# A change to a kernel

A Trainium2 kernel in raw Bass. Each change is traced through the code before it is run; then its result is given, and at the end why.

## The inputs

From the reference program:

~~~python
kernel_name = 'mk_sandwich_d1_jaxref_r8_31ab17'
~~~

The reference program's inputs, by name, type and shape:

~~~text
L0_attn_x: float32 [8, 256, 256]
L0_attn_w_qkv: float32 [3072, 256]
L0_attn_w_o: float32 [256, 2048]
L0_attn_qn_g: float32 [128]
L0_attn_qn_b: float32 [128]
L0_attn_kn_g: float32 [128]
L0_attn_kn_b: float32 [128]
L0_ffn_gate_w: float32 [8, 256]
L0_ffn_w_gate: float32 [8, 256, 176]
L0_ffn_w_up: float32 [8, 256, 176]
L0_ffn_w_down: float32 [8, 176, 256]
L0_ffn_shgate_w: float32 [256]
L0_ffn_shw_gate: float32 [256, 352]
L0_ffn_shw_up: float32 [256, 352]
L0_ffn_shw_down: float32 [352, 256]
~~~

## The kernel

This version passes the check below. Parts that the changes do not touch are left out, as marked.

~~~python
from contextlib import ExitStack
import concourse.bass as bass
from concourse import mybir
ALU = mybir.AluOpType
ACT = mybir.ActivationFunctionType
AXX = mybir.AxisListType.X
F32 = mybir.dt.float32
F32R = mybir.dt.float32r
NB = 8
S = 256
HID = 256
H = 16
# ... lines 13 to 20 left out
NT = NB * S // 128
# ... lines 22 to 60 left out
NPAIR = NT // 2
PAIR = {U1 + 3 + p: p for p in range(NPAIR)}
SEND = U1 + 3 + NPAIR + 4
PPE = 5
PSUM = U1 + NT - UFIRST + 1
WOVEN = 129
def item(q):
    return ITEM.get(q, ("", 0))
# ... lines 69 to 84 left out
def program(nc, x_d, wqkv_d, wo_d, gb_d, sw_d, ew_d, cs_d, const_d, route_d, spare_d, out_d):
    with ExitStack() as ctx:
# ... lines 87 to 98 left out
        X = sb("X", [128, NT, HID])
# ... lines 100 to 135 left out
        pT = pb("pT", 512)
# ... lines 137 to 141 left out
        wo_raw = [X[:, 4 + 2 * (i % 6):6 + 2 * (i % 6), :] for i in range(H // 2)]
# ... lines 143 to 195 left out
        yl = [part(stage, 0, 1024), part(stage, 1024, 1024), part(ropes, 0, 1024), part(ropes, 1024, 1024),
              part(ropes, 2048, 1024), part(ropes, 3648, 1024), part(stage, 2048, 1024), part(stage, 3072, 1024)]
        yl = [y.rearrange("p (t c) -> p t c", t=2) for y in yl]
# ... lines 199 to 206 left out
        mv2 = sb("mv2", [128, 4, 2, 2])
        lr2 = sb("lr2", [128, 4, 2])
        nb2 = sb("nb2", [128, 4, 2])
# ... lines 210 to 225 left out
        pair_row = [y[:, :, 0:HID] for y in yl[:PPE]]
        pair_row += [pSum[p][:, :].rearrange("p (t c) -> p t c", t=2) for p in range(NPAIR - PPE)]
# ... lines 228 to 251 left out
        s_shared, s_y, s_fapp = (sem(n) for n in ("s_shared", "s_y", "s_fapp"))
# ... lines 253 to 258 left out
        s_bn2, s_aggr2, s_h2, s_hUlo, s_fsum, s_fres = (
            sem(n) for n in ("s_bn2", "s_aggr2", "s_h2", "s_hUlo", "s_fsum", "s_fres"))
# ... lines 261 to 267 left out
        s_var, s_lr, s_ovar, s_olr, s_var2, s_lr2, s_nb2, s_qvar, s_rs = (
            sem(n) for n in ("s_var", "s_lr", "s_ovar", "s_olr", "s_var2", "s_lr2", "s_nb2", "s_qvar", "s_rs"))
# ... lines 270 to 280 left out
        def root_of(p):
            return p // 2 if p < 6 else p - 3
        def wait_place(e, x):
            if x < 3:
                e.wait_ge(s_qkv, 4 * NG)
            elif x < 7:
# ... lines 287 to 296 left out
        def _(e):
            e.dma_start(X[:, 0:2, :], x_d[:, 0:2, :]).then_inc(s_dx[0], 16)
# ... lines 299 to 305 left out
            e.dma_start(X[:, 2:4, :], x_d[:, 2:4, :]).then_inc(s_dx[1], 16)
            e.dma_start(X[:, 4:16, :], wo_d[:, 0:12 * HID].rearrange("p (h c) -> p h c", c=HID)).then_inc(s_dwo[0], 16)
            e.wait_ge(s_wo, 2)
            e.dma_start(X[:, 4:8, :], wo_d[:, 12 * HID:].rearrange("p (h c) -> p h c", c=HID)).then_inc(s_dwo[1], 16)
            e.wait_ge(s_wo, H // 2)
            for y in range(2, NB // 2 + 1):
                e.dma_start(X[:, 4 * y - 4:4 * y, :], x_d[:, 4 * y - 4:4 * y, :]).then_inc(s_dx[y], 16)
# ... lines 313 to 353 left out
            for p in range(NPAIR):
                if p == 6:
                    e.wait_ge(s_hU, NT)
                e.dma_start(yl[p], ys_d[4 * 128 * p:4 * 128 * (p + 1), :].rearrange(
                    "(t p k) c -> p t (k c)", t=2, k=2)).then_inc(s_dyl[p], 16)
            for p in range(NPAIR - 1):
                e.wait_ge(s_fres, p + 1)
                e.dma_start(out_d[:, 2 * p:2 * p + 2, :], X[:, 2 * p:2 * p + 2, :]).then_inc(s_out, 16)
            for m in (NT - 2, NT - 1):
                e.wait_ge(s_fres, m - NT + NPAIR + 2)
                e.dma_start(out_d[:, m:m + 1, :], X[:, m:m + 1, :]).then_inc(s_out, 16)
            e.wait_ge(s_out, 16 * (NPAIR + 1))
        @block.tensor
        def _(e):
# ... lines 368 to 372 left out
            def ln1_T(b):
# ... lines 374 to 376 left out
                elif b == 1:
# ... lines 378 to 385 left out
            def places(c):
# ... lines 387 to 392 left out
                elif c == 2:
# ... lines 394 to 406 left out
            def qkv(u, y):
# ... lines 408 to 418 left out
                for kk in range(2):
                    if b == 0 and t == 0 and g == 0 and kk == 0:
                        e.wait_ge(s_wqlo_p, 1)
                    elif b == 0 and t == 0:
# ... lines 423 to 474 left out
            def out_proj(n):
# ... lines 476 to 480 left out
                elif h == 0:
# ... lines 482 to 514 left out
            def u_rows(m):
                if m == 0:
                    e.wait_ge(s_logit, NB - 1)
                elif m == 1:
                    e.wait_ge(s_t2, 2 * NU)
                    e.wait_ge(s_v, NU)
                elif m == UFIRST:
                    e.wait_ge(s_uact, UFIRST)
                elif m == UFIRST + 1:
# ... lines 524 to 530 left out
            def u_gate(m):
# ... lines 532 to 534 left out
                elif m == UFIRST:
# ... lines 536 to 543 left out
            def u_up(m):
# ... lines 545 to 547 left out
                elif m != UFIRST:
# ... lines 549 to 618 left out
            def r_down(j):
# ... lines 620 to 622 left out
                elif j == 1:
# ... lines 624 to 629 left out
            def pair_results(p):
                e.wait_ge(s_dyl[p], 16)
                if p == PPE:
                    e.wait_ge(s_y, NRT)
                elif p == PPE + 1:
# ... lines 635 to 637 left out
                e.matmul(pair_row[p], ident, yl[p][:, :, 0:HID], start=True, stop=False, skip_group_check=True)
                e.matmul(pair_row[p], ident, yl[p][:, :, HID:2 * HID], start=False, stop=False, skip_group_check=True)
            def pair_shared(p):
                e.wait_ge(s_shared, 2 * p + 2)
                e.matmul(pair_row[p], ident, shpair[p].rearrange("p (t c) -> p t c", t=2), start=False, stop=True,
                         skip_group_check=True).then_inc(s_psum, 1)
            def ffn(q):
# ... lines 645 to 653 left out
                elif kind == "U":
# ... lines 655 to 657 left out
                if q == PSUM:
                    pair_results(PPE)
# ... lines 660 to 677 left out
                if q == PSUM:
                    pair_shared(PPE)
                    for p in range(PPE + 1, NPAIR):
# ... lines 681 to 815 left out
        def _(e):
# ... lines 817 to 825 left out
            def spread(t, which):
# ... lines 827 to 829 left out
                elif which == "B":
# ... lines 831 to 861 left out
            def soft_exp(n):
                z = n % 4
                e.wait_ge(s_max, n + 1)
                for t in range(2):
                    a = e.activation(P[:, z, span(t)], P[:, z, span(t)], ACT.Exp, bias=nmx[:, z, t:t + 1], scale=-1.0,
# ... lines 867 to 900 left out
            def ln2_apply(b):
                e.wait_ge(s_nb2, b + 1)
                if b == NB - 1:
                    e.wait_ge(s_slots, 1)
                for t in range(2):
                    a = e.activation(rows[:, 2 * b + t, 0:HID], X[:, 2 * b + t, :], ACT.Identity,
                                     bias=nb2[:, b % 4, t:t + 1], scale=lr2[:, b % 4, t:t + 1])
                a.then_inc(s_h2row, 2)
            def ln2_hi(b):
                e.wait_ge(s_ln2T, b + 1)
                e.wait_ge(s_qkv, min(16 * (b + 2), 4 * NG))
                e.activation(hT[:, (b + 1) % 2, 0, :, :], pB[b].rearrange("p (k c) -> p k c", k=2),
                             ACT.Copy).then_inc(s_h2hi, 1)
            def logit_lo(b):
                e.wait_ge(s_logits, b + 1)
                e.activation(L[:, 2 * b:2 * b + 2, :], pL[b][:, :, NR:2 * NR], ACT.Copy).then_inc(s_lglo, 1)
            def u_rows_hi(m):
                e.wait_ge(s_hU, m + 1)
                if m >= 4:
                    e.wait_ge(s_ugate, m - 3)
                    e.wait_ge(s_uup, m - 3)
                else:
                    e.wait_ge(s_score, NHEAD)
                e.activation(h2T[m][:, 0, :, :], pX2[m].rearrange("p (k c) -> p k c", k=2),
                             ACT.Copy).then_inc(s_hUhi, 1)
            def choice(c):
                a, b = CHUNKS[c]
                e.wait_ge(s_gap, c + 1)
                e.activation(rows[:, a:b, WDIFF:WDIFF + 1].rearrange("p t c -> p (t c)"), gap[c], ACT.Tanh,
                             scale=0.5).then_inc(s_wdiff, 1)
            def shared_gate(a, b):
                e.wait_ge(s_logit, b // 2)
                e.activation(sgate[:, a:b], L[:, a:b, NE:NE + 1].rearrange("p t c -> p (t c)"), ACT.Tanh,
                             scale=0.5).then_inc(s_sgate, 1)
            def u_silu(m):
                e.wait_ge(s_ugate, m + 1)
                if m == UFIRST:
                    e.wait_ge(s_ract, NRT)
                if m >= 2:
                    e.wait_ge(s_uact, m - 1)
                e.activation(sgb[m % 2], pG, ACT.Silu).then_inc(s_usilu, 1)
            def u_hi(m):
                e.wait_ge(s_uT, m + 1)
                if m >= 2:
                    e.wait_ge(s_udown, m - 1)
                e.activation(aTs[m % 2][:, 0, :], pAT, ACT.Copy).then_inc(s_uhi, 1)
            def u_out(m):
                e.wait_ge(s_udown, m + 1)
                if m == 0:
                    e.wait_ge(s_qkT, 2 * NU)
                    e.wait_ge(s_shalf, 1)
                elif m == 14:
                    e.wait_ge(s_shalf, 2)
                e.activation(sh[m], pD, ACT.Copy, scale=sgate[:, m:m + 1]).then_inc(s_shared, 1)
            def x_hi(j):
                e.wait_ge(s_xT, j + 1)
                if j >= 2:
                    e.wait_ge(s_rup, j - 1)
                else:
                    e.wait_ge(s_uup, 1)
                e.activation(xT[j % 2][:, 0, :, :], pX.rearrange("p (k c) -> p k c", k=2),
                             ACT.Copy).then_inc(s_xhi, 1)
            def r_silu(j):
                e.wait_ge(s_rup, j + 1)
                if j >= 2:
                    e.wait_ge(s_ract, j - 1)
                else:
                    e.wait_ge(s_uact, UFIRST)
                e.activation(sgb[j % 2][:, 0:HE], pR[j % 2][:, 0:HE], ACT.Silu).then_inc(s_rsilu, 1)
            def r_hi(j):
                e.wait_ge(s_rT, j + 1)
                if j >= 2:
                    e.wait_ge(s_rdown, j - 1)
                e.activation(aTr[j % 2][:, 0, :], pRT, ACT.Copy).then_inc(s_rhi, 1)
            def r_out(j):
                e.wait_ge(s_rdown, j + 1)
                e.wait_ge(s_wsel, j // 4 + 1)
                if j >= YRING:
                    e.wait_ge(*ys_done(j - YRING))
                e.activation(yb[j % YRING], pY[j % 2], ACT.Copy, scale=wsel[:, j % 16:j % 16 + 1]).then_inc(s_y, 1)
            def last_apply(p):
                e.wait_ge(s_nb2, NB + root_of(p) + 1)
                for t in range(2):
# ... lines 984 to 989 stand in the diff
                before2, g = item(q - 2)
                after, k = item(q + 1)
                before3, f3 = item(q - 3)
                if q == U1 - 1:
                    u_rows_hi(UFIRST)
                if q == U1:
                    r_out(f3)
                    r_hi(h)
                    u_silu(i)
                    r_out(g)
                    u_rows_hi(i + 1)
                    r_out(h)
                elif kind == "U":
                    u_silu(i)
                if kind == "U" and after == "U" and q != U1:
                    u_rows_hi(i + 1)
                if before2 == "U" and q > U1:
                    u_out(g)
                if before == "U" and q > U1:
                    u_hi(h)
                if after == "R":
                    x_hi(k)
                if kind == "R":
                    if before3 == "R":
                        r_out(f3)
                    r_silu(i)
                    if before == "R":
                        r_hi(h)
                p = PAIR.get(q - 1, 0)
                if 0 < p < 6 and p % 2 == 1:
                    last_apply(p - 1)
# ... lines 1021 to 1026 stand in the diff
            e.activation(gb[:, 2:4, :], gb[:, 2:4, :], ACT.Copy, scale=float(D) ** -0.5).then_inc(s_gain, 1)
            wq_hi(0, 1)
            wq_mean(1, 0)
            spread(0, "A")
            spread(0, "C")
            for s in range(WOVEN):
                n = s - LS
                tu, tr = divmod(s - 5, 2)
                if QFIRST <= s <= 2 * NU:
                    rope((s - 1) // 2, (s - 1) % 2)
                if is_head(s, 5) and n % 2 == 0:
                    pv_hi((n - 5) // 2)
                if is_head(s, 4):
                    probs_hi(n - 4)
                if s % 16 == 13 and s // 16 + 1 < NB:
                    ln1_hi(s // 16 + 1)
                fb, fs = divmod(s - LATE - 15, 16)
                if 0 <= fb < NB - 2 and fs == 12:
                    ln2_hi(fb)
                if 0 <= fb < NB - 2 and fs == 14:
                    logit_lo(fb)
                if 0 < s < QFIRST:
                    rope((s - 1) // 2, (s - 1) % 2)
                if 0 <= tu < NU:
                    qT_hi(tu, tr)
                if is_head(s, 1):
                    soft_exp(n - 1)
                if is_head(s, 2):
                    soft_norm(n - 2)
                if 0 <= fb < NB and fs == 0:
                    attn_out(fb)
                if 0 <= fb < NB - 2 and fs == 10:
                    ln2_apply(fb)
                if s == 2:
                    wq_mean(1, 1)
                    spread(1, "A")
                    spread(1, "C")
                if s == 3:
                    spread(0, "B")
                    wq_hi(1, 0)
                if s == 4:
                    wq_hi(1, 1)
                    spread(1, "B")
                for g in (2, 3):
                    for kk in range(2):
                        if s == MEAN[g, kk]:
                            wq_mean(g, kk)
                        if s == HI[g, kk]:
                            wq_hi(g, kk)
                if s in WOS:
                    wo_hi(WOS.index(s))
                if s in SWHI:
                    sw_hi(SWHI.index(s))
                if s == COUNT0 + 1:
                    choice(0)
            probs_hi(117)
            sw_hi(2)
            soft_exp(120)
            qT_hi(62, 0)
            soft_norm(119)
            probs_hi(118)
            pv_hi(58)
            soft_norm(120)
            soft_exp(121)
            soft_norm(121)
            probs_hi(119)
            ew_hi(0)
            qT_hi(62, 1)
            soft_exp(122)
            probs_hi(120)
            ln2_apply(6)
            qT_hi(63, 0)
            pv_hi(59)
            ln2_hi(6)
            soft_exp(123)
            qT_hi(63, 1)
            probs_hi(121)
            ew_hi(1)
            soft_exp(124)
            logit_lo(6)
# ... lines 1107 to 1189 left out
        def _(e):
            def ln1_stats(b):
                e.wait_ge(s_dx[b if b < 2 else b // 2 + 1], 16)
                for t in range(2):
                    a = e.bn_stats(st[:, t, :], X[:, 2 * b + t, :])
# ... lines 1195 to 1199 left out
            def ln1_apply(b):
# ... lines 1201 to 1203 left out
                for t in range(2):
                    a = e.tensor_scalar(hrow[:, t, :], X[:, 2 * b + t, :], mv[:, t, 0:1], lr[:, t:t + 1], ALU.subtract,
                                        ALU.mult)
                a.then_inc(s_hrow, 1)
            def ln1_lo(b):
                e.wait_ge(s_hThi, b + 1)
                e.tensor_tensor(hT[:, b % 2, 1, :, :], pA[:, :].rearrange("p (k c) -> p k c", k=2),
                                f(hT[:, b % 2, 0, :, :]), ALU.subtract).then_inc(s_hT, 1)
            def wq_mean0(kk):
                m = wmean[:, 0, 5 * kk:5 * kk + 5]
                e.wait_ge(s_dwq[kk], 16)
                e.tensor_reduce(m, raw_q[0][:, kk, 0:QKW].rearrange("p (h d) -> p h d", h=5), AXX,
                                ALU.add).then_inc(s_wsum, 1)
                e.wait_ge(s_wsum, kk + 1)
                e.tensor_scalar(m, m, 1.0 / D, None, ALU.mult).then_inc(s_wmean_d, 1)
            def wq_centre(g, kk):
# ... lines 1220 to 1224 left out
                e.tensor_tensor(qk, qk, wmean[:, g, 5 * kk:5 * kk + 5].unsqueeze(2).to_broadcast([128, 5, D]),
                                ALU.subtract).then_inc(s_wcen, 1)
            def wq_lo(g, kk):
                e.wait_ge(s_wqhi, 2 * g + kk + 1)
                e.tensor_tensor(WQ[:, g, 1, kk, :], raw_q[g][:, kk, :], f(WQ[:, g, 0, kk, :]),
                                ALU.subtract).then_inc(s_wqlo_d, 1)
            def put(dst, tab, vec, swapped):
                for z in range(2 if swapped else 1):
                    w = D // 2 if swapped else D
                    v = gb[:, vec:vec + 3:2, w * (1 - z) if swapped else 0:][:, :, 0:w]
                    a = e.tensor_tensor(dst[:, 0:2, w * z:w * z + w],
                                        tab[:, w * z:w * z + w].unsqueeze(1).to_broadcast([128, 2, w]), v, ALU.mult)
# ... lines 1237 to 1244 left out
            def rope_end(u):
# ... lines 1246 to 1248 left out
                e.tensor_tensor(t1[:, z3, :], t1[:, z3, :], t2[:, z, :], ALU.add).then_inc(s_rope_d, 1)
                e.wait_ge(s_rope_d, 1)
                e.wait_ge(s_rs, u + 1)
                e.tensor_tensor(v3, v3, rs[:, z, :].unsqueeze(2).to_broadcast([128, 5, D]),
                                ALU.mult).then_inc(s_rope_d, 1)
# ... lines 1254 to 1256 left out
                e.tensor_tensor(v3, v3, TB[:, u % 2, :, :], ALU.add).then_inc(s_rope, 1)
            def place_read(c):
# ... lines 1259 to 1262 left out
                e.tensor_tensor(place[c], pPos[c], ebase.unsqueeze(1).to_broadcast([128, b - a, NE]),
                                ALU.add).then_inc(s_placed, 1)
            def rope(u, y):
# ... lines 1266 to 1273 left out
                e.tensor_tensor(t1[:, z3, h0 * D:h1 * D], pQ[:, h0 * D:h1 * D],
                                TA[:, t, h0:h1, :].rearrange("p h d -> p (h d)"), ALU.mult)
# ... lines 1276 to 1278 left out
                e.tensor_tensor(dst, src[:, :, ::-1, :], tab, ALU.mult).then_inc(s_t2, 1)
                if y == 1:
                    e.tensor_tensor(vh[:, G % 4, t, 1, :], pQ[:, QKW:GW], f(vh[:, G % 4, t, 0, :]),
                                    ALU.subtract).then_inc(s_v, 1)
            def qT_lo(u, r):
# ... lines 1284 to 1287 left out
                e.tensor_tensor(dst[1], pT[:, 0:n * 128].rearrange("p (h c) -> p h c", h=n), f(dst[0]),
                                ALU.subtract).then_inc(s_qT, 1)
            def soft_max(n):
# ... lines 1291 to 1293 left out
                e.tensor_tensor(P[:, z, span(0)], ps[:, 128:256], mask[:, 128:256], ALU.add).then_inc(s_masked, 1)
                e.tensor_tensor_reduce(P[:, z, span(1)], ps[:, 256:512], mask[:, 0:256], -1.0, 3e38, ALU.add, ALU.min,
                                       nmx[:, z, 1:2])
                e.wait_ge(s_masked, n + 1)
                e.tensor_tensor_reduce(P[:, z, span(0)], ps[:, 0:128], P[:, z, span(0)], -1.0, 3e38, ALU.add, ALU.min,
# ... lines 1299 to 1303 left out
            def probs_lo(n):
                e.wait_ge(s_PThi, n + 1)
                e.tensor_tensor(PT[:, 1, n % 2, :], pP[:, 0:384], f(PT[:, 0, n % 2, :]),
                                ALU.subtract).then_inc(s_PT, 1)
            def pv_lo(i):
                e.wait_ge(s_aThi, i + 1)
                e.tensor_tensor(aT[:, 1, :], pA[:, :], f(aT[:, 0, :]), ALU.subtract).then_inc(s_aT, 1)
            def wo_lo(i):
                e.wait_ge(s_wohi, i + 1)
                e.tensor_tensor(WO[:, 1, 2 * i:2 * i + 2, :], wo_raw[i], f(WO[:, 0, 2 * i:2 * i + 2, :]),
                                ALU.subtract).then_inc(s_wo, 1)
# ... lines 1315 to 1323 left out
            def out_scale(b):
                e.wait_ge(s_olr, b + 1)
                for t in range(2):
                    a = e.tensor_scalar(osb[:, t, :], osb[:, t, :], mv[:, 2 + t, 0:1], lr[:, 2 + t:3 + t], ALU.subtract,
                                        ALU.mult)
                a.then_inc(s_oscale, 1)
            def out_add(b):
                e.wait_ge(s_oscale, b + 1)
                e.tensor_tensor(X[:, 2 * b:2 * b + 2, :], X[:, 2 * b:2 * b + 2, :], osb[:, :, :], ALU.add).then_inc(s_res, 1)
            def router_constants():
                e.wait_ge(s_droute, 16)
                e.tensor_scalar(one[:, :], uptri_raw[:, 0:2], 0.0, 1.0, ALU.mult, ALU.add).then_inc(s_ones, 1)
# ... lines 1336 to 1339 left out
                e.tensor_tensor(rw[:, :, 1, :], rw_raw, f(rw[:, :, 0, :]), ALU.subtract).then_inc(s_ones, 1)
            def ew_lo(x):
                e.wait_ge(s_ewhi, x + 1)
                e.tensor_tensor(ew[x][:, ELO:EW], ew_raw[x % 3][:, 0:EB], f(ew[x][:, 0:EB]),
                                ALU.subtract).then_inc(s_ewlo, 1)
            def ew_half(x):
                b = slice(EB, EH)
                e.wait_ge(s_ewhi, x + 1)
                e.tensor_tensor(ew[x][64:128, b], ew_raw[x % 3][64:128, b], f(ew[x][64:128, b]),
                                ALU.subtract).then_inc(s_ewhalf, 1)
            def shared_half(k, a, b):
                e.wait_ge(s_sgate, k + 1)
                e.tensor_scalar(sgate[:, a:b], sgate[:, a:b], 0.5, 0.5, ALU.mult, ALU.add).then_inc(s_shalf, 1)
# ... lines 1353 to 1356 left out
            def norm_aggr(k):
# ... lines 1358 to 1360 left out
                elif k >= 4:
                    e.wait_ge(s_nb2, NB + root_of(k - NB - 4) + 1)
                for t in range(2):
                    a = e.bn_aggr(mv2[:, k % 4, t, :], st2[:, t, :])
                a.then_inc(s_aggr2, 1)
            def ln2_stats(b):
                e.wait_ge(s_res, b + 1)
                if b >= 1:
                    e.wait_ge(s_aggr2, b)
                for t in range(2):
                    a = e.bn_stats(st2[:, t, :], X[:, 2 * b + t, :])
                a.then_inc(s_bn2, 1)
                norm_aggr(b)
            def ln2_lo(b):
                e.wait_ge(s_h2hi, b + 1)
                e.tensor_tensor(hT[:, (b + 1) % 2, 1, :, :], pB[b].rearrange("p (k c) -> p k c", k=2),
                                f(hT[:, (b + 1) % 2, 0, :, :]), ALU.subtract).then_inc(s_h2, 1)
            def logit(b):
                e.wait_ge(s_lglo, b + 1)
                e.tensor_tensor(L[:, 2 * b:2 * b + 2, :], pL[b][:, :, 0:NR], L[:, 2 * b:2 * b + 2, :],
                                ALU.add).then_inc(s_logit, 1)
            def u_rows_lo(m):
                e.wait_ge(s_hUhi, m + 1)
                e.tensor_tensor(h2T[m][:, 1, :, :], pX2[m].rearrange("p (k c) -> p k c", k=2),
                                f(h2T[m][:, 0, :, :]), ALU.subtract).then_inc(s_hUlo, 1)
            def u_act(m):
# ... lines 1387 to 1390 left out
                e.tensor_tensor(actb[m % 2][:, 0:NSH], sgb[m % 2], pU, ALU.mult).then_inc(s_uact, 1)
            def u_lo(m):
                e.wait_ge(s_uhi, m + 1)
                e.tensor_tensor(aTs[m % 2][:, 1, :], pAT, f(aTs[m % 2][:, 0, :]), ALU.subtract).then_inc(s_ulo, 1)
# ... lines 1395 to 1411 left out
            def route_first(c, y):
# ... lines 1413 to 1415 left out
                e.scalar_tensor_tensor(val[c], val[c], -64.0, iota.unsqueeze(1).to_broadcast([128, b - a, NE]), ALU.mult,
                                       ALU.add).then_inc(s_route, 1)
# ... lines 1418 to 1423 left out
            def route_next(c):
                a, b = CHUNKS[c]
                e.wait_ge(s_chain, 5 * c + 1)
                e.scalar_tensor_tensor(lw[c], oh12[c][:, 0, :, :], -3e38, L[:, a:b, 0:NE], ALU.mult,
                                       ALU.add).then_inc(s_route, 1)
            def route_gap(c):
                a, b = CHUNKS[c]
                e.tensor_tensor(gap[c], m12[c][:, 0, :], m12[c][:, 1, :], ALU.subtract).then_inc(s_gap, 1)
                e.wait_ge(s_chain, 5 * c + 2)
                e.tensor_tensor(oh[:, a:b, :], oh12[c][:, 0, :, :], oh12[c][:, 1, :, :], ALU.add).then_inc(s_oh, 1)
            def route_count(c):
                a, b = CHUNKS[c]
                e.wait_ge(s_oh, c + 1)
                e.tensor_reduce(fresh[c], f(oh[:, a:b, :]).rearrange("p t e -> p e t"), AXX,
                                ALU.add).then_inc(s_chain, 1)
# ... lines 1439 to 1441 left out
                else:
                    e.tensor_tensor(csum[:, c, :], f(csum[:, c - 1, :]), fresh[c], ALU.add).then_inc(s_csum, 1)
# ... lines 1444 to 1448 left out
                route_next(c)
                route_max(c, 1)
                route_first(c, 1)
                route_hot(c, 1)
            def ends(c, col):
                a, b = CHUNKS[c]
                return rows[:, a:b, col:col + 1].rearrange("p t c -> p (t c)")
            def place_own(c):
                a, b = CHUNKS[c]
                e.wait_ge(s_placed, c + 1)
                e.tensor_tensor(prod[c], oh12[c], place[c].unsqueeze(1).to_broadcast([128, 2, b - a, NE]),
                                ALU.mult).then_inc(s_chain, 1)
                e.wait_ge(s_chain, 5 * c + 4)
                e.tensor_reduce(s12[c], prod[c], AXX, ALU.add).then_inc(s_chain, 1)
            def place_ends(c):
                a, b = CHUNKS[c]
                e.wait_ge(s_wdiff, c + 1)
                e.tensor_scalar(ends(c, WSEC), ends(c, WDIFF), -0.5, 0.5, ALU.mult, ALU.add)
                e.wait_ge(s_chain, 5 * c + 5)
                e.tensor_copy(ends(c, SLOT1), s12[c][:, 0, :])
                e.tensor_copy(slots[:, :, a:b], s12[c]).then_inc(s_slots, 1)
            def tile_ends():
                k = 5 * len(CHUNKS)
                e.wait_ge(s_cnt, 1)
                e.tensor_tensor(tl[0], pCnt.unsqueeze(2).to_broadcast([128, NE, 16]),
                                k128.unsqueeze(1).to_broadcast([128, NE, 16]), ALU.is_gt).then_inc(s_chain, 1)
                e.wait_ge(s_chain, k + 1)
                e.tensor_reduce(n8, tl[0], AXX, ALU.add).then_inc(s_chain, 1)
                e.wait_ge(s_chain, k + 2)
                e.tensor_tensor(tl[1], n8.unsqueeze(1).to_broadcast([128, NE, NE]), low8, ALU.mult).then_inc(s_chain, 1)
                e.wait_ge(s_chain, k + 3)
                e.tensor_reduce(end8, tl[1], AXX, ALU.add).then_inc(s_chain, 1)
            def tile_list():
                k = 5 * len(CHUNKS)
                e.wait_ge(s_chain, k + 4)
                e.tensor_tensor(cum39, end8.unsqueeze(1).to_broadcast([128, NRT, NE]),
                                jrow.unsqueeze(2).to_broadcast([128, NRT, NE]), ALU.is_le).then_inc(s_chain, 1)
                e.wait_ge(s_chain, k + 5)
                e.tensor_reduce(ej, cum39, AXX, ALU.add).then_inc(s_chain, 1)
                e.wait_ge(s_chain, k + 6)
                e.tensor_scalar(wj, ej, float(NE - 1), float(EW), ALU.min, ALU.mult).then_inc(s_chain, 1)
                e.tensor_tensor(cum39, cum39, n8.unsqueeze(1).to_broadcast([128, NRT, NE]), ALU.mult).then_inc(s_chain, 1)
                e.wait_ge(s_chain, k + 8)
                e.tensor_scalar(rlist[:, 1, :], wj, float(EAT), None, ALU.add)
                e.tensor_reduce(bj, cum39, AXX, ALU.add).then_inc(s_chain, 1)
                e.wait_ge(s_chain, k + 9)
                e.scalar_tensor_tensor(bj, bj, -128.0, jrow, ALU.mult, ALU.add).then_inc(s_chain, 1)
                e.wait_ge(s_chain, k + 10)
                e.scalar_tensor_tensor(own, ej, float(NTOK), bj, ALU.mult, ALU.add).then_inc(s_chain, 1)
                e.wait_ge(s_chain, k + 11)
                e.tensor_copy(rlist[:, 0, :], own).then_inc(s_list, 1)
            def x_lo(j):
                e.wait_ge(s_xhi, j + 1)
                e.tensor_tensor(xT[j % 2][:, 1, :, :], pX.rearrange("p (k c) -> p k c", k=2),
                                f(xT[j % 2][:, 0, :, :]), ALU.subtract).then_inc(s_xlo, 1)
            def r_act(j):
                e.wait_ge(s_rsilu, j + 1)
                if j >= 2:
                    e.wait_ge(s_rT, j - 1)
                else:
                    wait_scattered(e)
                    e.memset(ractb[j][:, HE:HA + 64], 0.0)
                    e.memset(ractb[j][:, HA + 64 + HE - HA:HP], 0.0)
                e.tensor_tensor(ractb[j % 2][:, 0:HE], sgb[j % 2][:, 0:HE], pR[j % 2][:, HE:NSH], ALU.mult)
                e.tensor_tensor(ractb[j % 2][:, HA + 64:HA + 64 + HE - HA], sgb[j % 2][:, HA:HE],
                                pR[j % 2][:, HE + HA:NSH], ALU.mult).then_inc(s_ract, 1)
            def r_lo(j):
                e.wait_ge(s_rhi, j + 1)
                e.tensor_tensor(aTr[j % 2][:, 1, :], pRT, f(aTr[j % 2][:, 0, :]), ALU.subtract).then_inc(s_rlo, 1)
            def last_sum(p):
                e.wait_ge(s_ysum, p + 1)
                e.wait_ge(s_shared, 2 * p + 2)
                e.tensor_tensor(yl[p][:, :, 0:HID], yl[p][:, :, 0:HID], shpair[p].rearrange("p (t c) -> p t c", t=2),
                                ALU.add).then_inc(s_fsum, 1)
                e.wait_ge(s_fsum, p + 1)
            def last_stats(p):
                if p >= PPE:
                    e.wait_ge(s_psum, p - PPE + 1)
                    e.wait_ge(s_aggr2, NB + p)
                for t in range(2):
# ... lines 1529 to 1544 stand in the diff
                                ALU.add).then_inc(s_fres, 1)
            def ffn(q):
                kind, i = item(q)
                before, h = item(q - 1)
                after, k = item(q + 1)
                if q == U1 - 1:
                    u_rows_lo(UFIRST)
                if q == U1:
                    r_lo(h)
                if kind == "U" and after == "U":
                    u_rows_lo(i + 1)
                if q in PAIR:
                    if PAIR[q] < PPE:
                        last_sum(PAIR[q])
                    last_stats(PAIR[q])
                if before == "U" and q > U1:
                    u_lo(h)
                if kind == "U":
                    u_act(i)
                if after == "R":
                    x_lo(k)
                if kind == "R":
# ... lines 1567 to 1582 stand in the diff
            ln1_apply(0)
            wq_mean0(1)
            wq_centre(0, 1)
            ln1_lo(0)
            wq_lo(0, 1)
            table1("A")
            table1("C")
            for s in range(WOVEN):
                n = s - LS
                tu, tr = divmod(s - 5, 2)
                if is_head(s, 2):
                    soft_rinv(n - 2)
                if is_head(s, 5) and n % 2 == 0:
                    pv_lo((n - 5) // 2)
                if is_head(s, 4):
                    probs_lo(n - 4)
                if s % 16 == 13 and s // 16 + 1 < NB:
                    ln1_lo(s // 16 + 1)
                fb, fs = divmod(s - LATE - 15, 16)
                if 0 <= fb < NB - 2 and fs == 12:
                    ln2_lo(fb)
                if 0 <= fb < NB - 2 and fs == 14:
                    logit(fb)
                if 0 < s < QFIRST:
                    rope((s - 1) // 2, (s - 1) % 2)
                if 0 <= tu < NU:
                    qT_lo(tu, tr)
                if QFIRST <= s <= 2 * NU:
                    rope((s - 1) // 2, (s - 1) % 2)
                if is_head(s, 0):
                    soft_max(n)
                if s % 16 == 6 and s // 16 + 1 < NB:
                    ln1_stats(s // 16 + 1)
                if 0 <= fb < NB - 1:
                    if fs == 1:
                        out_stats(fb)
                    if fs == 7 and fb < NB - 2:
                        ln2_stats(fb)
                if s == 2:
                    wq_centre(1, 0)
                    wq_centre(1, 1)
                if s == 4:
                    wq_lo(1, 0)
                    wq_lo(1, 1)
                    rope_end(1)
                for g in (2, 3):
                    for kk in range(2):
                        if s == CENTRE[g, kk]:
                            wq_centre(g, kk)
                        if s == LO[g, kk]:
                            wq_lo(g, kk)
                if s in WOS:
                    wo_lo(WOS.index(s))
                if s == ZERO:
                    router_constants()
                if s == 108:
                    route_max(0, 0)
                if s == 109:
                    route_first(0, 0)
                if s == 111:
                    route_hot(0, 0)
                if s == 112:
                    route_next(0)
                if s == 113:
                    route_max(0, 1)
                if s == 114:
                    route_first(0, 1)
                if s == 115:
                    route_hot(0, 1)
                if s == 117:
                    route_gap(0)
            probs_lo(117)
            soft_rinv(119)
            soft_max(121)
            soft_rinv(120)
            route_count(0)
            place_own(0)
            place_ends(0)
            out_scale(6)
            pv_lo(58)
# ... lines 1663 to 1778 left out
        def _(e):
            def root(n, src, dst, scale, s_of, s_variance, s_root, k):
                e.wait_ge(*s_of)
                e.tensor_scalar(dst, src, scale, EPS, ALU.mult, ALU.add).then_inc(s_variance, 1)
# ... lines 1783 to 1786 left out
            def rope(u):
# ... lines 1788 to 1793 left out
                e.tensor_tensor(t1[:, z3, :], t1[:, z3, :], t2[:, z, :], ALU.add).then_inc(s_add, 1)
                e.wait_ge(s_add, k)
                e.wait_ge(s_rs, u + 1)
                e.tensor_tensor(v3, v3, rs[:, z, :].unsqueeze(2).to_broadcast([128, 5, D]),
                                ALU.mult).then_inc(s_mul, 1)
# ... lines 1799 to 1803 left out
                e.tensor_tensor(v3, v3, TB[:, t, :, :], ALU.add).then_inc(s_rope, 1)
            def put(dst, tab, vec, swapped):
                for z in range(2 if swapped else 1):
                    w = D // 2 if swapped else D
                    v = gb[:, vec:vec + 3:2, w * (1 - z) if swapped else 0:][:, :, 0:w]
                    a = e.tensor_tensor(dst[:, 0:2, w * z:w * z + w],
                                        tab[:, w * z:w * z + w].unsqueeze(1).to_broadcast([128, 2, w]), v, ALU.mult)
                return a
            def ln1_apply(b):
                e.wait_ge(s_lr, b + 1)
                e.wait_ge(s_ln1T, b)
                for t in range(2):
                    a = e.tensor_scalar(hrow[:, t, :], X[:, 2 * b + t, :], mv[:, t, 0:1], lr[:, t:t + 1], ALU.subtract,
                                        ALU.mult)
                a.then_inc(s_hrow, 1)
            def out_scale(b):
                e.wait_ge(s_olr, b + 1)
                for t in range(2):
                    a = e.tensor_scalar(osb[:, t, :], osb[:, t, :], mv[:, 2 + t, 0:1], lr[:, 2 + t:3 + t], ALU.subtract,
                                        ALU.mult)
                a.then_inc(s_oscale, 1)
            def out_add(b):
                e.wait_ge(s_oscale, b + 1)
                e.tensor_tensor(X[:, 2 * b:2 * b + 2, :], X[:, 2 * b:2 * b + 2, :], osb[:, :, :], ALU.add).then_inc(s_res, 1)
            def out_root(b):
                root(2, mv[:, 2:4, 1], lr[:, 2:4], 1.0, (s_oaggr, b + 1), s_ovar, s_olr, b)
            def norm_root(k):
                e.wait_ge(s_aggr2, k + 1)
                e.tensor_scalar(nb2[:, k % 4, :], mv2[:, k % 4, :, 0], -1.0, None, ALU.mult)
                root(2, mv2[:, k % 4, :, 1], lr2[:, k % 4, :], 1.0, (s_aggr2, k + 1), s_var2, s_lr2, k)
                e.wait_ge(s_lr2, k + 1)
                e.tensor_tensor(nb2[:, k % 4, :], nb2[:, k % 4, :], lr2[:, k % 4, :], ALU.mult).then_inc(s_nb2, 1)
# ... lines 1836 to 1839 left out
            def last_root(p, n):
                k = NB + root_of(p)
                if p >= 4:
                    e.wait_ge(s_fapp, p + n - 4)
# ... lines 1844 to 1846 left out
                e.wait_ge(s_aggr2, NB + p + n)
                e.tensor_scalar(lr2[:, z, :], mv2[:, z, :, 1], 1.0, EPS, ALU.mult, ALU.add).then_inc(s_var2, 1)
                if p < NPAIR - 1:
                    e.tensor_scalar(nb2[:, z, :], mv2[:, z, :, 0], -1.0, None, ALU.mult)
                e.wait_ge(s_var2, k + 1)
                e.tensor_tensor(lr2[:, z, :], lr2[:, z, :], half[:, 0:2 * n].rearrange("p (a b) -> p a b", a=n),
                                ALU.pow).then_inc(s_lr2, 1)
                if p < NPAIR - 1:
                    e.wait_ge(s_lr2, k + 1)
                    e.tensor_tensor(nb2[:, z, :], nb2[:, z, :], lr2[:, z, :], ALU.mult).then_inc(s_nb2, 1)
# ... lines 1857 to 1864 left out
            def sw_lo(i):
                e.wait_ge(s_swhi, i + 1)
                a, b = SWPART[i]
                e.tensor_tensor(sw[1][:, a:b], sw_raw[i], f(sw[0][:, a:b]), ALU.subtract).then_inc(s_swlo, 1)
# ... lines 1869 to 1875 left out
            def r_select(g):
# ... lines 1877 to 1884 left out
                e.tensor_tensor(weq[:, 0:n], ends(SLOT1), own[:, a:b], ALU.subtract).then_inc(s_weq, 1)
# ... lines 1886 to 1888 left out
                e.tensor_tensor(weq[:, 4:4 + n], weq[:, 0:n], ends(WDIFF), ALU.mult).then_inc(s_weq, 1)
                e.wait_ge(s_weq, 4 * g + 3)
                e.tensor_tensor(wsel[:, y:y + n], weq[:, 4:4 + n], ends(WSEC), ALU.add)
                e.tensor_tensor(weq[:, 0:n], weq[:, 0:n], ends(TOK2), ALU.add).then_inc(s_weq, 1)
# ... lines 1893 to 1898 left out
            def last_ysum(p):
                e.wait_ge(s_dyl[p], 16)
                e.tensor_tensor(yl[p][:, :, 0:HID], yl[p][:, :, 0:HID], yl[p][:, :, HID:2 * HID],
                                ALU.add).then_inc(s_ysum, 1)
            def ffn(q):
# ... lines 1904 to 1917 left out
                if q + 3 in PAIR and 3 <= PAIR[q + 3] < PPE:
                    last_ysum(PAIR[q + 3])
                p = PAIR.get(q, 0)
                if 0 < p < 6 and p % 2 == 1:
                    last_root(p - 1, 2)
                elif p >= 6:
# ... lines 1924 to 1928 left out
            e.tensor_tensor(WQ[:, 0, 1, 0, :], raw_q[0][:, 0, :], f(WQ[:, 0, 0, 0, :]),
                            ALU.subtract).then_inc(s_wqlo_p, 1)
# ... lines 1931 to 1933 left out
            for t in range(2):
# ... lines 1935 to 1937 left out
                e.tensor_tensor(TB[:, t, 0:2, :], TB[:, t, 0:2, :], ctmp[:, t, :, :], ALU.add).then_inc(s_tab_p, 1)
# ... lines 1939 to 2076 left out
~~~

## The check

Each version is built for the chip and then run in the instruction-level simulator with its race detector on. The run must end, and the outputs must be finite and agree with the reference within bounds. A version can fail by a data race, a semaphore race, a deadlock, NaN or inf, wrong values, a read of memory that it has not written, or a refusal by the build. The simulator fills memory that was never written with NaN and refuses most reads of bytes that still belong to an earlier tile.

## Change 1, to the kernel above

~~~diff
--- before.py
+++ after.py
@@ -984,6 +984,10 @@
                     a = e.activation(yl[p][:, t, 0:HID], pair_row[p][:, t, :], ACT.Identity, bias=nb2[:, p % 4, t:t + 1],
                                      scale=lr2[:, p % 4, t:t + 1])
                 a.then_inc(s_fapp, 1)
+            def last_centre(p):
+                e.wait_ge(s_fsum, PPE + 1)
+                e.activation(yl[p][:, 1, 0:HID], pair_row[p][:, 1, :], ACT.Identity,
+                             bias=nb2[:, p % 4, 1:2]).then_inc(s_fapp, 1)
             def ffn(q):
                 kind, i = item(q)
                 before, h = item(q - 1)
@@ -1021,6 +1025,8 @@
                     last_apply(p)
                 elif p == 6:
                     last_apply(p)
+                elif p == 7:
+                    last_centre(p)
             wq_hi(0, 0)
             ln1_hi(0)
             e.wait_ge(s_dtab, 32)
@@ -1529,16 +1535,20 @@
                     a = e.bn_stats(st2[:, t, :], pair_row[p][:, t, :])
                 a.then_inc(s_bn2, 1)
                 norm_aggr(NB + p)
-            def last_scale(p):
-                e.wait_ge(s_lr2, NB + root_of(p) + 1)
-                for t in range(2):
-                    a = e.tensor_scalar(yl[p][:, t, 0:HID], pair_row[p][:, t, :], mv2[:, p % 4, t, 0:1],
-                                        lr2[:, p % 4, t:t + 1], ALU.subtract, ALU.mult)
-                a.then_inc(s_fapp, 1)
-            def last_add_tile(p, t):
-                e.wait_ge(s_fapp, p + 1)
-                e.tensor_tensor(X[:, 2 * p + t, :], X[:, 2 * p + t, :], yl[p][:, t, 0:HID],
-                                ALU.add).then_inc(s_fres, 1)
+            def last_mean(p):
+                e.wait_ge(s_aggr2, NB + p + 1)
+                e.tensor_scalar(nb2[:, p % 4, 1:2], mv2[:, p % 4, 1, 0:1], -1.0, None, ALU.mult).then_inc(s_fsum, 1)
+            def last_centre(p):
+                e.tensor_scalar(yl[p][:, 0, 0:HID], pair_row[p][:, 0, :], mv2[:, p % 4, 0, 0:1], None,
+                                ALU.subtract).then_inc(s_fsum, 1)
+            def last_scale_add(p, t):
+                if t == 0:
+                    e.wait_ge(s_lr2, NB + root_of(p) + 1)
+                    e.wait_ge(s_fsum, PPE + 2)
+                else:
+                    e.wait_ge(s_fapp, p + 1)
+                e.scalar_tensor_tensor(X[:, 2 * p + t, :], yl[p][:, t, 0:HID], lr2[:, p % 4, t:t + 1], X[:, 2 * p + t, :],
+                                       ALU.mult, ALU.add).then_inc(s_fres, 1)
             def last_add(p):
                 e.wait_ge(s_fapp, p + 1)
                 e.tensor_tensor(X[:, 2 * p:2 * p + 2, :], X[:, 2 * p:2 * p + 2, :], yl[p][:, :, 0:HID],
@@ -1567,16 +1577,21 @@
                     if before == "R":
                         r_lo(h)
                     r_act(i)
-                p = PAIR.get(q - 2, 0)
-                if 0 < p < 6 and p % 2 == 1:
-                    last_add(p - 1)
-                    last_add(p)
+                p = PAIR.get(q, 0)
+                if p == 3:
+                    last_add(0)
+                    last_add(1)
                 elif p == 6:
-                    last_add(p)
+                    last_add(2)
+                    last_add(3)
                 elif p == 7:
-                    last_scale(p)
+                    last_mean(7)
+                    last_add(4)
+                    last_centre(7)
+                    last_add(5)
+                    last_add(6)
                     for t in range(2):
-                        last_add_tile(p, t)
+                        last_scale_add(7, t)
             ln1_stats(0)
             wq_mean0(0)
             wq_centre(0, 0)
~~~

### Trace

1. Hunks in order.
 - ScalarE gains `last_centre(p)`: wait on `s_fsum`, read `pair_row[p][:, 1, :]` and `nb2[:, p % 4, 1:2]`, write `yl[p][:, 1, 0:HID]`, increment `s_fapp`.
 - ScalarE `ffn` calls it when `PAIR.get(q - 1, 0)` is 7.
 - VectorE loses `last_scale` and `last_add_tile`. It gains `last_mean` (writes `nb2`), `last_centre` (PSUM tile 0 to `yl`) and `last_scale_add` (writes `X`, increments `s_fres`).
 - VectorE `ffn` keys its adds on `PAIR.get(q, 0)`: pairs 0 and 1 at p 3, pairs 2 and 3 at p 6, the rest at p 7.

2. Does `s_fsum >= 6` mean that the mean is ready? `last_sum` runs for `PAIR[q] < PPE`, so p = 0..4 gives 5. `last_mean(7)` gives 6 and VectorE `last_centre(7)` gives 7. All these increments come from VectorE, whose queue the Trainium skill's PSUM page calls strict FIFO. ScalarE's `e.wait_ge(s_fsum, PPE + 1)` is therefore first met by `last_mean`. VectorE's own `PPE + 2` = 7 is met by its centre. Both counts are right.

3. `s_fapp`: ScalarE adds one per `last_apply` for pairs 0 to 6, reaching 7, and `last_centre(7)` makes 8. `last_add(4)`, `(5)` and `(6)` wait for 5, 6 and 7. `last_scale_add(7, 1)` waits for `p + 1` = 8. All producers now sit on ScalarE in pair order, so no count can be met by the wrong pair. The Pool waits `p + n - 4` are 2, 3 and 4 for roots 4, 6 and 7, all below 8.

4. Slot 3 of `nb2`: `last_mean(7)` writes `nb2[:, 3, 1:2]`. The earlier reader is `last_apply(3)`. Is that read finished? At p 6 VectorE runs `last_add(3)`, with `e.wait_ge(s_fapp, p + 1)` = 4, earlier in its program. That closes the write-after-read. The earlier Pool writer, `last_root(2, 2)`, was waited on by ScalarE through `s_nb2` before that apply. `last_root(7, 1)` skips `nb2` under `if p < NPAIR - 1`. The `z` of `last_root(6, 1)` is in left-out lines; its operand widths with n = 1 cover one slot.

5. `mv2` slot 3: `last_mean` waits `s_aggr2 >= NB + 8` = 16, which `norm_aggr(15)` raises at the end of `last_stats(7)` in the same call. That covers the mean reads of both `last_mean` and the later `last_centre`. Pool's variance read is also only a read.

6. `lr2`: roots run as (0,2), (2,2), (4,2), (6,1), (7,1), with k = 8, 9, 10, 11, 12. `NB + root_of(7) + 1` is 8 + 4 + 1 = 13, so the wait is the fifth last root. The tile-1 call has no such wait, but it follows tile 0's wait on the same queue.

7. `yl[7]`: both halves are overwritten after PE has read them. `last_stats(7)` waits `s_psum >= 3`, and that increment is on `pair_shared(7)`, after `pair_results(7)` in PE order. ScalarE inherits this through `s_fsum` 6. VectorE reads tile 0 after `s_fsum` 7 and tile 1 after `s_fapp` 8. The two writes are disjoint halves.

8. Deadlock: VectorE now blocks at q = U1+10 on ScalarE work done at q = U1+11. Could ScalarE need VectorE first? `last_stats(5)` at U1+8 waits for PE's work at `PSUM`, which needs the shared results of every U. Since `last_stats` precedes `u_lo` within a call, the passing version requires PSUM <= U1+8, so the last U is at U1+6 or before. `pair_results(PPE)` also waits `s_y >= NRT`, so R items are done. At U1+11 no item work stands before `last_centre`, only its wait on `last_mean`. `SEND` is U1+15; the loop's range is left out, but the old VectorE add used PAIR at q - 2, up to U1+12.

9. Moved adds: pairs 0 and 1 stay at U1+6; pairs 2 and 3 move from U1+8 to U1+9, and pairs 4 and 5 stay at U1+10, with pair 6 moving from U1+11 to U1+10. At U1+9 `last_stats(6)` comes before the adds, so root 6 is not held. `last_add(6)` at U1+10 needs `last_apply(6)` on ScalarE at U1+10, fed by Pool's root 6. No cycle.

10. Output: `s_fres` is 7 after `last_add(6)`, then 8 and 9. The DMA waits are p + 1 for pairs 0 to 6, then 14 - 16 + 8 + 2 = 8 and 9. They match the tiles in order.

11. Values: (x - mean) is formed as x + (-mean) on ScalarE and by subtract on VectorE; `ALU.mult` by `lr2` then `ALU.add` of `X` gives the old result. The bias and scalars are [128, 1]; `scalar_tensor_tensor` takes the argument order used in `route_first`. Its two SBUF tensors start at partition 0, and no GpSimd PSUM access is added.

12. Bank use: ScalarE reads `pair_row[7][:, 1, :]` and VectorE reads `pair_row[7][:, 0, :]`. Both are halves of `pSum[2]`, 512 fp32 columns and so one 2 KiB bank. After `s_fsum` 6 no semaphore orders the two reads. The Trainium skill's PSUM page says that two engines reading one bank and quadrant at once collide, reads against reads included.

13. Is overlap expected? Between `last_mean` and VectorE's centre sits `last_add(4)`: 512 fp32 elements, about (58 + 512) / 0.96 = 594 ns. The ScalarE read is 256 elements, about (172 + 256) / 1.2 = 357 ns by the errata table. ScalarE should be free by then: after `last_stats(6)` VectorE spends two 512-element adds and the pair 7 statistics, which covers root 6 and `last_apply(6)`. The reads then fall apart in time, though by timing only. No bytes are written by either, so an access-pair race on data does not exist; only a bank rule applied to unordered reads would object.

14. Weighing: counts, slots, order and arithmetic close. The riskiest new write is `nb2` slot 3, closed by `last_add(3)`'s wait on `s_fapp` 4. The one open fault is the unordered pair of reads on one bank, possible rather than certain. The forecast is a pass, with a data race as the main alternative.

Verdict before the run: it passes the check (chance of passing: 64 in 100).

### Result

The version failed with a data race.

~~~text
PsumBankConflict: PSUM bank conflict (core 0): Activation READ(pT) and the earlier DVE READ(pT) both use PSUM bank 2, partitions 0-31, and nothing orders them: the earlier instruction is DVE instruction #1921 and engine Activation is only synchronized with DVE instructions through #1919.
Prior Instruction I-14708 : DVE TensorScalarPtr out=[dt.float32@stage_set+3072:[[6144, 128], [1, 256]]] in=[dt.float32@pT_set:[[512, 128], [1, 256]], dt.float32@mv2_set+12:[[16, 128], [1, 1]]] op0=AluOpType.subtract reverse0=False op1=AluOpType.bypass reverse1=False apply_transpose=False is_tensor_scalar_addr=False is_scalar_tensor_tensor=False is_tensor_tensor_scan=False negate_second_output=False  update:S[s_fsum]++1
Current Instruction I-11713 : ACT Activation wait:S[s_fsum]>=6 out=[dt.float32@stage_set+3584:[[6144, 128], [1, 256]]] in=[dt.float32@pT_set+256:[[512, 128], [1, 256]], dt.float32@nb2_set+7:[[8, 128], [1, 1]], 1, 0] func=ActivationFunctionType.Identity  update:S[s_fapp]++1
~~~

## Trying a fix

Step 12 found this fault. The Activation read of `pT` waits for `s_fsum` 6, raised by `last_mean`, likely DVE #1919; the unordered centre read is #1921 and raises `s_fsum` to 7. ScalarE must wait for `PPE + 2`, which still covers the mean.

~~~diff
--- before.py
+++ after.py
@@ -986,5 +986,5 @@
                 a.then_inc(s_fapp, 1)
             def last_centre(p):
-                e.wait_ge(s_fsum, PPE + 1)
+                e.wait_ge(s_fsum, PPE + 2)
                 e.activation(yl[p][:, 1, 0:HID], pair_row[p][:, 1, :], ACT.Identity,
                              bias=nb2[:, p % 4, 1:2]).then_inc(s_fapp, 1)
~~~

`s_fsum` reaches 7 only when VectorE's centre has finished, so the ScalarE read of the same bank comes after it. That centre needs only `last_add(4)`, whose `s_fapp` 5 ScalarE raises earlier in its program, so no cycle appears. VectorE touches only SBUF afterwards, and its tile 1 step still waits for `s_fapp` 8. The remaining risk is a second fault hidden behind this one, perhaps in left-out uses of `nb2`; it looks small. Chance of passing: 93 in 100.

The patched version passed the check.

The run confirms that ordering the two reads is enough for the check; the patched version was not run on a chip. The patch cures the fault. It keeps the tile split, but gives up any overlap of the ScalarE centre with `last_add(4)` or the VectorE centre. The code shows another place, which no run tested: keep ScalarE's wait and make VectorE's centre wait for `s_fapp` at 8.

## Why change 1 failed

The deciding rule is in the Trainium skill's PSUM page: two engines that access one bank and quadrant at once collide, reads against reads included. Before the change, `last_scale` read both tiles of the row on VectorE alone, so its queue kept the two reads apart.

A chip could meet the fault: by that page, overlapping reads raise `PSUM_COLLISION` and mostly return wrong data. Whether these two overlap depends on timing.

The trace in hindsight. Step 12 found the exact pair. Steps 13 and 14 discounted it. Step 13 said the reads "fall apart in time, though by timing only" and that "only a bank rule applied to unordered reads would object". The run fails on exactly such a rule and files it under data race, so estimated durations could not close it. Step 14's "possible rather than certain" repeats that error.

Step 13 also assumes that ScalarE is free when the mean lands. No semaphore ensures that: before VectorE's centre, `last_add(4)` waits only for `s_fapp` 5, not for `last_apply(6)`.

Step 2 holds for what it asks: 6 shows that the mean in `nb2` is ready. It says nothing of the bank, which the patch orders by the count of 7.

Step 8 gives too wide a reason: `last_stats(5)` needs `s_psum` at 1, which `pair_shared(5)` raises after waiting for `s_shared` at 12, not for all 16 shared results. The failure does not turn on this.

To carry over. When two of TensorE, ScalarE and VectorE access one PSUM bank and quadrant, require a semaphore order between the accesses, reads and disjoint columns included, and never accept estimated durations in its place.
